# A change to a kernel

A Trainium2 kernel in raw Bass. Each change is traced through the code before it is run; then its result is given, and at the end why.

## The inputs

From the reference program:

~~~python
kernel_name = 'mk_conv_attn_hybrid_d4_conv_nhwc768_r4_341aa6'
~~~

The reference program's inputs, by name, type and shape:

~~~text
x: float32 [8, 16, 16, 192]
L0_conv_norm1_w: float32 [192]
L0_conv_norm1_b: float32 [192]
L0_conv_qkv_w: float32 [192, 576]
L0_conv_qkv_b: float32 [576]
L0_conv_proj_w: float32 [192, 192]
L0_conv_proj_b: float32 [192]
L0_conv_rel_pos_h: float32 [27, 16]
L0_conv_rel_pos_w: float32 [27, 16]
L0_conv_norm2_w: float32 [192]
L0_conv_norm2_b: float32 [192]
L0_conv_fc1_w: float32 [192, 768]
L0_conv_fc1_b: float32 [768]
L0_conv_fc2_w: float32 [768, 192]
L0_conv_fc2_b: float32 [192]
L1_conv_w1: float32 [2, 8, 24, 24]
L1_conv_w2: float32 [2, 8, 24, 24]
L1_conv_b1: float32 [2, 8, 24]
L1_conv_b2: float32 [2, 8, 24]
L2_attn_Wqkv: float32 [192, 576]
L2_attn_bqkv: float32 [576]
L2_attn_Wo: float32 [192, 192]
L2_attn_bo: float32 [192]
L2_attn_Wconv: float32 [12, 1, 33, 1]
L2_ffn_router_w: float32 [8, 192]
L2_ffn_w1: float32 [8, 512, 192]
L2_ffn_w2: float32 [8, 192, 512]
L3_attn_w_qkv: float32 [192, 576]
L3_attn_w_proj: float32 [192, 192]
L3_ffn_router_w: float32 [192, 8]
L3_ffn_w1: float32 [8, 192, 768]
L3_ffn_b1: float32 [8, 768]
L3_ffn_w2: float32 [8, 768, 192]
L3_ffn_b2: float32 [8, 192]
~~~

## The kernel

This version passes the check below. Parts that the changes do not touch are left out, as marked.

~~~python
import math
from contextlib import ExitStack, contextmanager
import concourse.bass as bass
from concourse import mybir
F32 = mybir.dt.float32
BF16 = mybir.dt.bfloat16
F16 = mybir.dt.float16
I32 = mybir.dt.int32
U32 = mybir.dt.uint32
ALU = mybir.AluOpType
ACT = mybir.ActivationFunctionType
AX = mybir.AxisListType
B, HH, WW, C = 8, 16, 16, 192
T = HH * WW
P = 128
NT = B * T // P
TI = T // P
NH, HD = 12, 16
# ... lines 19 to 22 left out
WQ = W0 // 2
EXT = T - W0
PADS = W0 - 4
# ... lines 26 to 33 left out
def free(ap, *dims):
    return bass.AP(tensor=ap.tensor, offset=ap.offset, ap=[list(ap.ap[0])] + [list(d) for d in dims])
def rows(ap, offset, *dims):
    return bass.AP(tensor=ap.tensor, offset=offset, ap=[list(d) for d in dims])
# ... lines 38 to 41 left out
    for (sem, _), value in zip(waits, values):
# ... lines 43 to 45 left out
class Stage:
    def __init__(self, nc, name):
        self.nc, self.name, self.ctx, self.used = nc, name, ExitStack(), []
    def __enter__(self):
        self.ctx.__enter__()
        return self
    def __exit__(self, *e):
        left = self.ctx.__exit__(*e)
        numbers = sorted(self.used)
        first = 0
        for k in range(1, len(numbers) + 1):
            if k == len(numbers) or numbers[k] != numbers[k - 1] + 1:
                self.nc.gpsimd.sem_clear(range(numbers[first], numbers[k - 1] + 1))
                first = k
        return left
    def sb(self, name, shape, dt=F32):
        return self.ctx.enter_context(self.nc.sbuf_tensor(f"{self.name}_{name}", shape, dt))
    def ps(self, name, shape=(P, 512), dt=F32):
        return self.ctx.enter_context(self.nc.psum_tensor(f"{self.name}_{name}", list(shape), dt))
    def sem(self, name):
        sem = self.ctx.enter_context(self.nc.semaphore(f"{self.name}_{name}"))
        self.used.append(sem.num)
        return sem
    def sems(self, names):
        return [self.sem(n) for n in names.split()]
    def block(self, drained=True):
        return self.ctx.enter_context(self.nc.Block(no_gpsimd_drain=not drained))
def carve(buf, **shapes):
    tiles, at = {}, 0
# ... lines 75 to 85 left out
        for dst, src in self.transfers:
# ... lines 87 to 91 left out
        self.nc, self.G, self.eps = st.nc, G, eps
# ... lines 93 to 95 left out
        self.parts_done, self.mv_done, self.pow_done, self.kept = st.sems("stat_parts stat_mv stat_pow stat_kept")
# ... lines 97 to 100 left out
        for sem, value in ready:
# ... lines 102 to 114 left out
    def __init__(self, st, G, weights=None, tiles=None):
        self.st, self.G, self.weights = st, G, weights
        self.xn, self.both = tiles or (st.sb("xn", [P, 2, TI, C]), st.sb("xT", [CH, 2, 2 * T]))
        self.xT = [self.both[:, :, u * T:(u + 1) * T] for u in range(2)]
        self.psT = [st.ps(f"psT{u}") for u in range(2)]
# ... lines 120 to 124 left out
            nc.vector.tensor_scalar(self.xn[:, u, t, :], self.G["X"][:, bass.ds(k, 1), :].rearrange("p a c -> p (a c)"),
                                    self.G["MEAN"][:, bass.ds(k, 1)], self.G["RSTD"][:, bass.ds(k, 1)],
                                    ALU.subtract, ALU.mult).then_inc(self.normed, 1)
# ... lines 128 to 133 left out
                mm = nc.tensor.transpose(ps[:, k, t * P:(t + 1) * P], self.xn[:, u, t, k * CH:(k + 1) * CH], self.G["ident"][:, :])
# ... lines 135 to 164 left out
    def __init__(self, st, G, name, prt, dims, n=2, dmas=1, rests=(), lasting=None):
        self.G, self.n, self.unit = G, n, 16 * dmas
# ... lines 167 to 204 left out
    return bass.AP(tensor=base.tensor, offset=base.offset, ap=[list(d) for d in dims])
# ... lines 206 to 210 left out
def opening(nc, G, x, w, w_conv, consts, lasting):
    with Stage(nc, "l0q") as st:
        ROWS = HB * WS
        late = carve(G["early1"], W=(CH, 2, 3 * C), KF0=(CH, 2, T), KF1=(CH, 2, T))
        W, KF = late["W"], (late["KF0"], late["KF1"])
# ... lines 216 to 230 left out
        ident_in, w_in, b_in, vb_in, tables_in, taps_in, first_in, kb_in, kb_out = st.sems("ident_in w_in b_in vb_in tables_in taps_in first_in kb_in kb_out")
# ... lines 232 to 236 left out
        block = st.block()
# ... lines 238 to 372 left out
                nc.tensor.matmul(psE[:, 0:P], G["ident"][:, :], G["ident"][:, :], start=True, stop=True)
# ... lines 374 to 389 left out
                nc.tensor.matmul(psR[:, :], G["ident"][0:CH, :], QF[:, 0, c % 4 * 2 * T:(c % 4 + 1) * 2 * T], start=True, stop=True)
# ... lines 391 to 504 left out
GQ = 4
HG = NH // GQ
MROW = 3
# ... lines 508 to 513 left out
        self.G, self.out = G, out
        self.XN = st.sb("XN", [P, NT, C])
        self.xT = [st.sb(f"xT{u}", [CH, 2, T]) for u in range(2)]
        self.psL = st.ps("psL")
        self.normed, self.turned, self.xT_done, self.l_mm = st.sems("normed turned xT_done l_mm")
        self.x_kept, self.x_out, self.xn_kept = st.sems("x_kept x_out xn_kept")
    def normalise(self, nc, i):
        G = self.G
        for k in range(TI * i, TI * (i + 1)):
            nc.vector.tensor_scalar(self.XN[:, k, :], G["X"][:, k, :], G["MEAN"][:, k:k + 1], G["RSTD"][:, k:k + 1], ALU.subtract, ALU.mult).then_inc(self.normed, 1)
# ... lines 524 to 528 left out
                mm = nc.tensor.transpose(ps[:, k, t * P:(t + 1) * P], self.XN[:, TI * i + t, k * CH:(k + 1) * CH], self.G["ident"][:, :])
# ... lines 530 to 545 left out
        X, xn = self.G["X"][:, tiles, :], self.G["xn3"]
# ... lines 547 to 561 left out
        M = [st.sb(f"M{k}", [MROW * GQ, W2], BF16) for k in range(2)]
# ... lines 563 to 568 left out
        V = G["VA"]
# ... lines 570 to 572 left out
        stack_in, rows_in = [st.sem(f"stack_in{k}") for k in range(ring)], [st.sem(f"rows_in{k}") for k in range(ring)]
        s_full, max_done, split, split_done, m_turned, m_copied = st.sems("s_full max_done split split_done m_turned m_copied")
        t_full, exp_done, av_done, o_copied, grouped, inverted, norm_done = st.sems("t_full exp_done av_done o_copied grouped inverted norm_done")
        o_turned, ot_done, y_full, x_added, ident_done, ones_done = st.sems("o_turned ot_done y_full x_added ident_done ones_done")
        block = st.block()
# ... lines 578 to 685 left out
                    mm = nc.tensor.transpose(psO[k % 2][:, c * P:(c + 1) * P], sums[k % 2][:, c * P:(c + 1) * P], G["ident"][:, :])
# ... lines 687 to 694 left out
                        mm = nc.tensor.transpose(ps[0:CH, c * P:(c + 1) * P], O[p % 2][:, c, a * CH:(a + 1) * CH], G["ident"][:, :])
# ... lines 696 to 713 left out
                nc.tensor.matmul(psS[0][:, 0:NH * 32], G["ident"][:, :], V[:, c, :, :].rearrange("p h d -> p (h d)"), start=True, stop=True)
# ... lines 715 to 826 left out
PKP = EXT * 2
# ... lines 828 to 845 left out
def window_attention(nc, G, w_out, transfers, lasting, mf):
    with Stage(nc, "l0a") as st:
# ... lines 848 to 857 left out
        M = [st.sb(f"M{k}", [MROW * GQ, W2], BF16) for k in range(2)]
# ... lines 859 to 864 left out
        VA, VE, VP = G["VA"], G["VE"], G["VP"]
# ... lines 866 to 868 left out
        stack_in, rows_in = [st.sem(f"stack_in{k}") for k in range(ring)], [st.sem(f"rows_in{k}") for k in range(ring)]
        s_full, max_done, split, split_done, m_turned, m_copied = st.sems("s_full max_done split split_done m_turned m_copied")
        t_full, exp_done, av_done, o_copied, grouped, inverted, norm_done = st.sems("t_full exp_done av_done o_copied grouped inverted norm_done")
# ... lines 872 to 874 left out
        block = st.block()
# ... lines 876 to 938 left out
                        nc.gpsimd.tensor_tensor(G["X"][:, :, :], G["X"][:, :, :], free(G["pb"][:, 0:1], [0, NT], [1, C]), ALU.add).then_inc(x_biased, 1)
# ... lines 940 to 943 left out
        def _(pe):
# ... lines 945 to 969 left out
            def turn_max(k):
# ... lines 971 to 977 left out
                for c in range(5):
                    n = PKP if c == 4 else WQ
                    at = W0 if c == 4 else A0[c // 2] + c % 2 * WQ
# ... lines 981 to 1029 left out
                    mm = nc.tensor.transpose(psO[k % 2][:, c * P:(c + 1) * P], sums[k % 2][:, c * P:(c + 1) * P], G["ident"][:, :])
# ... lines 1031 to 1038 left out
                        mm = nc.tensor.transpose(ps[0:CH, c * P:(c + 1) * P], O[p % 2][:, c, a * CH:(a + 1) * CH], G["ident"][:, :])
# ... lines 1040 to 1054 left out
                        nc.tensor.matmul(psB[:, 0:P], G["ident"][0:CH, :], G["QF"][:, 0, 0:P], start=True, stop=True)
# ... lines 1056 to 1122 left out
        def _(dve):
            dve.wait_ge(zeroed, 2)
            def maxima(n, s):
# ... lines 1126 to 1129 left out
                if j < 2:
                    mx = nc.vector.tensor_reduce(nmax[k % 2][0:WQ, 2 * j:2 * (j + 1), s], psS[item % 2][0:WQ, 0:2 * W0].rearrange("p (t k) -> p t k", t=2),
                                                 AX.X, ALU.max, negate=True)
                else:
                    mx = nc.vector.tensor_reduce(nmax[k % 2][0:PKP, 4:5, s], psS[item % 2][0:PKP, 0:PKP + PADS].rearrange("p (t k) -> p t k", t=1),
# ... lines 1135 to 1169 left out
        self.nc, self.G, self.st = st.nc, G, st
# ... lines 1171 to 1199 left out
        for W in (self.W1, self.W2):
            self.nc.gpsimd.tensor_scalar(W[:, :, 0, :], W[:, :, 2, :], -1.0, None, ALU.mult).then_inc(self.negated, 1)
    def constant_rows(self):
        R, V = CH + 1, self.nc.vector
# ... lines 1204 to 1226 left out
        for sem, value in ready:
# ... lines 1228 to 1252 left out
        V, std, var, rstd = self.nc.vector, self.std, self.var, self.rstd
# ... lines 1254 to 1276 left out
        self.nc, self.G = st.nc, G
        self.xn = G["spare_xn"].rearrange("p (t c) -> p t c", t=4)
        self.xT = G["spare_xT"].rearrange("p (k n) -> p k n", k=2)
# ... lines 1280 to 1297 left out
def l0_mlp(nc, G, w, gn, w_next, mf):
    with Stage(nc, "l0m") as st:
        NP, W2 = B // 2, 2 * T
        W1, b1, Wd, b2 = (G["mlp"][n] for n in ("W1", "b1", "W2", "b2"))
        xn, xT = [mf.xn, st.sb("xn1", [P, 4, 2 * P])], [mf.xT, st.sb("xT1", [P, 2, W2])]
        normed, turned, xT_done = mf.normed, mf.turned, mf.xT_done
        hT = [st.sb(f"hT{b}", [P, MF, W2]) for b in range(2)]
        psT = [st.ps(f"psT{k}") for k in range(2)]
        psH = [st.ps(f"psH{k}") for k in range(4)]
        psY = [st.ps(f"psY{k}") for k in range(2)]
        h_mm, h_done, y_full, x_added, x_biased = st.sems("h_mm h_done y_full x_added x_biased")
        xw_out, permuted, x_in = st.sems("xw_out permuted x_in")
# ... lines 1310 to 1376 left out
        def _(act):
# ... lines 1378 to 1381 left out
            def hidden(p):
                if p >= 2:
                    act.wait_ge(y_full, 2 * (p - 1))
                for m in range(MF):
                    act.wait_ge(h_mm, MF * p + m // 2 * 2 + 2)
                    nc.scalar.activation(hT[p % 2][:, m, :], psH[(MF * p + m) % 4][:, :], ACT.Gelu, bias=b1[:, m:m + 1]).then_inc(h_done, 1)
# ... lines 1388 to 1434 left out
def l1_afno(nc, G, w, consts, transfers, gn, lf):
    with Stage(nc, "l1") as st:
# ... lines 1437 to 1446 left out
        psY = [st.ps(f"psY{u}") for u in range(2)]
        psM, psV = st.ps("psM"), st.ps("psV")
        xs_done, = st.sems("xs_done")
        f_mm, f_done, z1_mm, r_done, c1_done, z2_mm, zb_mm, low_done, c2_done, lowb_done, cb_done, y_mm, x_done = st.sems(
            "f_mm f_done z1_mm r_done c1_done z2_mm zb_mm low_done c2_done lowb_done cb_done y_mm x_done")
        early = Early(st, transfers)
        xw_out, permuted, x_in = st.sems("xw_out permuted x_in")
# ... lines 1454 to 1598 left out
        def _(dve):
# ... lines 1600 to 1602 left out
            def hidden(i, a):
                u = i % 2
                dve.wait_ge(r_done, 2 * i + a + 1)
                if i >= 2:
                    dve.wait_ge(z2_mm, i - 1)
                    dve.wait_ge(zb_mm, i // 2)
                V.tensor_tensor(C1[0:CH, a, :, u * NF:(u + 1) * NF], by_part(UP[u][:, a, :]), by_part(DN[u][:, a, :]), ALU.subtract).then_inc(c1_done, 1)
# ... lines 1610 to 1662 left out
LM = 16
SEG = T // LM
NG = 2 * B
def landmark_tiles(G, buf, w, consts):
    t = G["marks"] = carve(buf, W=(CH, 2, 3 * C), Wo=(CH + 1, 2, C), bones=(CH, CH), vb=(P, C), qkb=(CH, 4), hm=(CH, HB),
                           RW=(CH, 2, E), ones=(P, P), desc=(P, E), tiles_at=(P, SLOT_TILES), before=(P, E, E), steps=(P, NT))
# ... lines 1669 to 1671 left out
class LandmarkFront:
# ... lines 1673 to 1711 left out
    def project(self, bank, i, m0, done):
        W, xT = self.G["marks"]["W"], self.xT[i % 2]
# ... lines 1714 to 1721 left out
    def project_values(self, bank, i):
        W, xT = self.G["marks"]["W"], self.xT[i % 2]
# ... lines 1724 to 1747 left out
def l2_features(nc, G, w, consts, transfers, lf):
    with Stage(nc, "l2p") as st:
# ... lines 1750 to 1756 left out
        psT = [st.ps(f"psT{u}") for u in range(2)]
# ... lines 1758 to 1766 left out
        ident = G["ident"]
# ... lines 1768 to 1898 left out
        def _(dve):
# ... lines 1900 to 1930 left out
            def kept(i):
# ... lines 1932 to 1957 left out
def l2_inverse(nc, G, consts, spare):
    with Stage(nc, "l2i") as st:
        hm, bones = (G["marks"][n] for n in ("hm", "bones"))
        K2L, K3, MB = G["K2L"], G["K3"], G["MB"]
        mx, den, inv, K3C = st.sb("mx", [CH, NG]), st.sb("den", [CH, NG]), st.sb("inv", [CH, NG]), st.sb("K3C", [CH, NG, LM])
        K2, K2T, V0 = (st.sb(n, [CH, NG, CH]) for n in ("K2", "K2T", "V0"))
        WIDE = CH + LM
        U, U2, D = *(st.sb(n, [CH, NG, WIDE]) for n in ("U", "U2")), spare
# ... lines 1966 to 2028 left out
        def _(dve):
# ... lines 2030 to 2073 left out
            for b in range(NBK):
                dve.wait_ge(mb_mm, b + 1)
                nc.vector.tensor_tensor(of_heads(MB[:, gs(b), :]), free(ps[b][0:CH, 0:1], [LM, GB], [0, HB], [1, LM]), masks(GB), ALU.mult).then_inc(mb_done, 1)
# ... lines 2077 to 2079 left out
SLOT_TILES = -(-(2 * B * T + E * (P - 1)) // (2 * P)) * 2
CAP = B * T // E
def route_transfers(G, w_router, transposed, constants_too):
    t, consts = G["marks"], G["consts"]
    out = [(t["RW"][:, k, :], rows(w_router, k * CH, [1, CH], [C, E]) if transposed else w_router[k * CH:(k + 1) * CH, :]) for k in range(2)]
    if constants_too:
# ... lines 2086 to 2092 stand in the diff
        D = 2
        if top == 2:
            XN = st.sb("XN", [P, NT, C])
            xT = [st.sb(f"xT{u}", [CH, 2, T]) for u in range(2)]
# ... lines 2097 to 2100 left out
        RW, ones, desc, tiles_at, before, steps_of = (G["marks"][n] for n in ("RW", "ones", "desc", "tiles_at", "before", "steps"))
        tri, onesb, earlier, count, token = (G[n] for n in ("tri", "onesb", "earlier", "count", "token"))
        grid = lambda name, dt=F32: st.sb(name, [P, NT, E], dt)
        Z, W, EQ, RK = grid("Z"), grid("W"), grid("EQ"), grid("RK")
# ... lines 2105 to 2107 left out
        m, mx, best, den, top_p, drop = (small(n) for n in ("m", "mx", "best", "den", "top_p", "drop"))
# ... lines 2109 to 2116 left out
        psI, psU, psP, psTab = (st.ps(n) for n in ("psI", "psU", "psP", "psTab"))
        if top == 2:
            psT, psL = [st.ps(f"psT{u}") for u in range(2)], st.ps("psL")
            psO, psY = [psU, psP], [psTab, st.ps("psY1")]
        else:
            psL = front.psL
        normed, turned, xT_done, l_mm, kept = st.sems("normed turned xT_done l_mm kept")
# ... lines 2124 to 2133 stand in the diff
            if top == 2:
                sp.wait_ge(kept, 16 * B)
        @block.tensor
        def _(pe):
            def turn(i):
# ... lines 2139 to 2142 left out
                for t in range(TI):
                    for k in range(2):
                        mm = nc.tensor.transpose(ps[:, k, t * P:(t + 1) * P], XN[:, TI * i + t, k * CH:(k + 1) * CH], G["ident"][:, :])
                mm.then_inc(turned, 1)
            def logits(i):
                pe.wait_ge(xT_done, i + 1)
# ... lines 2149 to 2155 stand in the diff
                    pe.wait_ge(o_done, i - D + 1)
                for a in range(2):
                    mm = nc.tensor.matmul(psO[i % D][0:CH, a * T:(a + 1) * T], G["MB"][:, 2 * i + a, :], G["K1T"][:, a, i * T:(i + 1) * T], start=True, stop=True)
                mm.then_inc(o_mm, 1)
            def project(i):
                pe.wait_ge(o_done, i + 1)
                if i >= D:
                    pe.wait_ge(x_done, i - D + 1)
                else:
                    pe.wait_ge(o_ones, D)
# ... lines 2166 to 2170 left out
            for i in range(B + lag + 1 if top == 2 else 0):
# ... lines 2172 to 2174 left out
                    project(i - 1)
                if lag <= i < B + lag:
# ... lines 2177 to 2182 stand in the diff
            pe.wait_ge(tot_done, 1)
            nc.tensor.matmul(psP[:, 0:NT * E], TT[:, :], earlier[:, 0:NT * E], start=False, stop=True)
            nc.tensor.matmul(psP[:, NT * E:NT * E + E], TT[:, :], earlier[:, NT * E:], start=True, stop=True).then_inc(pre_mm, 1)
# ... lines 2186 to 2203 stand in the diff
                    step[0] += 1
                    ins.then_inc(pool_chain, 1)
# ... lines 2206 to 2208 left out
                then(nc.gpsimd.tensor_tensor(te_cmp[:], free(tiles_at[:, 0:1], [1, SLOT_TILES], [0, E]), free(ends[:, 0:1], [0, SLOT_TILES], [1, E]), ALU.subtract))
                then(nc.gpsimd.tensor_scalar(te_cmp[:], te_cmp[:], 0.0, None, ALU.is_ge))
                for n in (E // 2, E // 4, E // 8):
                    then(nc.gpsimd.tensor_tensor(te_cmp[:, :, 0:n], te_cmp[:, :, 0:n], te_cmp[:, :, n:2 * n], ALU.add))
# ... lines 2213 to 2218 stand in the diff
                step = [0]
                def then(ins):
# ... lines 2221 to 2226 left out
                then(nc.gpsimd.tensor_tensor(GR[:, :], top_p[:, :], TG[:, :, 1], ALU.subtract))
                then(nc.gpsimd.tensor_scalar(GR[:, :], GR[:, :], PIECE, None, ALU.mult))
# ... lines 2229 to 2234 stand in the diff
                act.wait_ge(turned, i + 1)
                if i >= 2:
                    act.wait_ge(l_mm, i - 1)
                nc.scalar.activation(xT[i % 2][:, :, :], psT[i % 2][0:CH, :].rearrange("p (k n) -> p k n", k=2), ACT.Copy).then_inc(xT_done, 1)
                act.dma_start(rows(G["xn"], i * T * row, [row, P], [P * row, TI], [1, C]), XN[:, TI * i:TI * (i + 1), :]).then_inc(kept, 16)
            act.wait_ge(shifted, 1)
            nc.scalar.activation(flat(Z), flat(Z), ACT.Exp).then_inc(exp_done, 1)
        @block.vector
        def _(dve):
            def normalise(i):
                dve.wait_ge(stats.kept, i + 3)
                for k in range(TI * i, TI * (i + 1)):
                    nc.vector.tensor_scalar(XN[:, k, :], G["X"][:, k, :], G["MEAN"][:, k:k + 1], G["RSTD"][:, k:k + 1], ALU.subtract, ALU.mult).then_inc(normed, 1)
            def with_conv(i):
                dve.wait_ge(o_mm, i + 1)
                if i >= D:
                    dve.wait_ge(y_mm, i - D + 1)
                nc.vector.tensor_tensor(XO[i % D][0:CH], psO[i % D][0:CH, :].rearrange("p (a n) -> p a n", a=2), G["CV"][:, :, i * T:(i + 1) * T], ALU.add).then_inc(o_done, 1)
            def residual(i):
                X = G["X"][:, TI * i:TI * (i + 1), :]
                dve.wait_ge(y_mm, i + 1)
                nc.vector.tensor_tensor(X, psY[i % D][:, 0:TI * C].rearrange("p (t c) -> p t c", t=TI), X, ALU.add).then_inc(x_done, 1)
                stats.vector(nc, dve, i, i % 2, (x_done, i + 1))
            if top == 2:
                for k in range(D):
                    nc.vector.memset(XO[k][CH:, 0, :], 1.0).then_inc(o_ones, 1)
                for i in range(B + 2):
                    if i < B:
                        with_conv(i)
                    if 1 <= i < B + 1:
# ... lines 2265 to 2300 stand in the diff
            ranks = psP[:, 0:NT * E].rearrange("p (t e) -> p t e", t=NT)
            dve.wait_ge(pre_mm, 1)
            if top == 2:
                link(V.tensor_tensor(over[:], free(psP[:, NT * E:NT * E + 1], [1, E], [0, NT]), free(steps_of[:, 0:1], [0, E], [1, NT]), ALU.is_gt))
                link(V.tensor_reduce(tl[:, :], over[:], AX.X, ALU.add))
                link(V.tensor_tensor(chosen[:], free(tl[:, 0:1], [0, E], [1, E]), before[:, :, :], ALU.mult))
                V.tensor_reduce(base[:, :], chosen[:], AX.X, ALU.add).then_inc(base_done, 1)
# ... lines 2308 to 2313 left out
            else:
# ... lines 2315 to 2319 left out
                link(V.tensor_tensor(SI[:, 0, :], best[:, :], drop[:, :], ALU.add))
            link(V.tensor_scalar(HI[:], SI[:], 7, None, ALU.arith_shift_right))
            link(V.tensor_scalar(LO[:], SI[:], P - 1, None, ALU.bitwise_and))
            n = top * NT
            V.tensor_tensor(OH[:], free(count[:, 0:1], [0, n], [1, TILES]), free(HI[:, 0, 0:1], [1, n], [0, TILES]), ALU.is_equal).then_inc(hot_done, 1)
# ... lines 2325 to 2333 stand in the diff
                    else:
                        dve.wait_ge(pieces_done, 1)
                        V.tensor_tensor(OHT[:].rearrange("p t (w n) -> p t w n", w=WAYS), free(OH[:, 0, 0:1], [TILES, NT], [0, WAYS], [1, TILES]), free(TG[:, 0, 0:1], [WAYS, NT], [1, WAYS], [0, TILES]), ALU.mult).then_inc(hot_done, 1)
            if top == 2:
# ... lines 2338 to 2341 left out
            if top == 2:
                V.tensor_copy(G["tab"][:, :], tab).then_inc(slots_done, 1)
                link(V.tensor_scalar(te[:, :], tab, 0.0, -1.0 - B * T, ALU.is_gt, ALU.mult))
                link(V.tensor_tensor(te[:, :], tab, te[:, :], ALU.add))
                V.tensor_scalar(G["token_at"][:, :], te[:, :], float(B * T), float(B * T - 1), ALU.add, ALU.min).then_inc(slots_done, 1)
# ... lines 2347 to 2354 left out
class ExpertWeights:
    def __init__(self, nc, G, w1t, w2t):
        self.nc, self.G, self.w1t, self.w2t = nc, G, w1t, w2t
    def __call__(self, st):
        self.w_in, = st.sems("w_in")
        return self
    def sync(self, sp):
        half = E * FI // 2
        for j in range(2):
            for p0, count, k, c0 in SPLIT:
                sp.dma_start(self.G["W1T"][p0:p0 + count, k, j * half:(j + 1) * half], rows(self.w1t, c0 * E * FI + j * half, [E * FI, count], [1, half])).then_inc(self.w_in, 16)
            m = E * FI // P // 2
            sp.dma_start(self.G["W2T"][:, j * m:(j + 1) * m, :], rows(self.w2t, j * half * C, [C, P], [P * C, m], [1, C])).then_inc(self.w_in, 16)
        sp.wait_ge(self.w_in, 16 * 8)
RING = 4
def slots_of_pairs(eng, slot):
# ... lines 2371 to 2373 left out
    with eng.Fori(0, pairs // RING - 1) as q:
        for s in range(RING):
            slot(q, s, lambda ahead: True)
    for s in range(RING):
        slot(pairs // RING - 1, s, lambda ahead: s + ahead < RING)
# ... lines 2379 to 2385 stand in the diff
        HT = [[st.sb(f"HT{b}{t}", [P, NM, P]) for t in range(2)] for b in range(2)]
        Y = [st.sb(f"Y{r}", [P, 2, C]) for r in range(RING)]
        psX, psY = st.ps("psX"), st.ps("psY")
        psH = [[st.ps(f"psH{b}{t}") for t in range(2)] for b in range(2)]
        psT = [st.ps(f"psT{t}") for t in range(2)]
        x_in, y_out = rows_in, rows_out
# ... lines 2392 to 2394 left out
        W, gk, den = st.sb("W", [P, NT, E]), [st.sb(f"gk{k}", [P, NT]) for k in range(2)], st.sb("den", [P, NT])
        chain, placed = st.sems("chain placed")
        early = Early(st, transfers)
        block = st.block(drained=False)
# ... lines 2399 to 2407 left out
        def _(pool):
            at = lambda table, k: bass.IndirectOffsetOnAxis(ap=table[:, k:k + 1], axis=0)
            def fetch(p):
                pool.wait_ge(xt_mm, p + 1)
                for t in range(2):
                    pool.indirect_dma_start(out=X[p % RING][:, t, :], out_offset=None, in_=G["xn"], in_offset=at(G["token_at"], 2 * p + t)).then_inc(x_in[p % RING], 16)
            def put(p):
                pool.wait_ge(y_done, p + 3)
                for t in range(2):
# ... lines 2417 to 2423 stand in the diff
                if p + RING < PAIRS:
                    fetch(p + RING)
                put(p)
                if 2 <= p < PAIRS - 2:
                    pool.wait_ge(y_out[(p - 2) % RING], 32 * ((p - 2) // RING + 1))
                    pool.sem_inc(y_free, 1)
        @block.tensor
# ... lines 2431 to 2436 stand in the diff
                pe.wait_ge(xt_done, p + 1)
                for t in range(2):
                    nc.tensor.transpose(psX[:, t * P:(t + 1) * P], X[s % RING][:, t, 0:P], G["ident"][:, :])
                nc.tensor.transpose(psX[halves[0], 2 * P:3 * P], X[s % RING][:, 0, P:], G["ident"][:, :])
                mm = nc.tensor.matmul(psX[halves[1], 2 * P:3 * P], X[s % RING][:, 1, P:], G["ident"][:, :], start=True, stop=True)
# ... lines 2442 to 2516 left out
            def link(ins):
                steps[0] += 1
                ins.then_inc(chain, 1)
                dve.wait_ge(chain, steps[0])
# ... lines 2521 to 2543 left out
class AllExperts:
    def __init__(self, nc, ctx, w1, w2):
# ... lines 2546 to 2549 left out
        self.a_in = [self.st.sem(f"a_in{e}") for e in range(E)]
        self.b_in = [self.st.sem(f"b_in{e}") for e in range(E)]
# ... lines 2552 to 2560 left out
            self.load_second(sp, e)
    def load_first(self, sp, e):
# ... lines 2563 to 2579 stand in the diff
        TC = CAP // P
        @block.sync
# ... lines 2582 to 2588 left out
        def _(pool):
            at = lambda table, k: bass.IndirectOffsetOnAxis(ap=table[:, k:k + 1], axis=0)
            def fetch(e):
                if e >= D:
                    pool.wait_ge(r_done, TC * (e - D + 1))
                for t in range(TC):
                    pool.indirect_dma_start(out=X[e % D][:, t, :], out_offset=None, in_=G["xn3"], in_offset=at(G["token_at"], TC * e + t)).then_inc(x_in[e % D], 16)
            def put(e):
                for t in range(TC):
# ... lines 2598 to 2606 stand in the diff
                put(e)
                if e + D < E:
                    fetch(e + D)
            for b in range(2):
                pool.wait_ge(r_out[b], 16 * TC * (E // 2))
        @block.tensor
        def _(pe):
            def turn(e):
                b = e % 2
                pe.wait_ge(x_in[e % D], (e // D + 1) * 16 * TC)
# ... lines 2617 to 2622 left out
            def hidden(e):
                b = e % 2
                pe.wait_ge(xt_done, e + 1)
                pe.wait_ge(weights.a_in[e], 16)
                for k2 in range(H3):
                    at = H3 * e + k2
                    if at >= 2:
                        pe.wait_ge(h_done, at - 1)
                    bank = psH[at % 2]
                    for h in range(2):
                        m = 2 * k2 + h
                        nc.tensor.matmul(bank[h][:, 0:CAP], W1[e][:, 0, m * P:(m + 1) * P], XT[b][:, 0, :], start=True, stop=False)
                    for h, half in ((0, slice(0, HALF)), (1, slice(HALF, P))):
                        m = 2 * k2 + h
                        mm = nc.tensor.matmul(bank[h][:, 0:CAP], W1[e][half, 1, m * P:(m + 1) * P], XT[b][half, 1, :], start=False, stop=True)
                    mm.then_inc(h_mm, 1)
            def result_of(e):
                b = e % 2
                pe.wait_ge(h_done, H3 * (e + 1))
                pe.wait_ge(weights.b_in[e], 16)
                for t in range(TC):
                    if e >= 1:
                        pe.wait_ge(z_done, TC * (e - 1) + t + 1)
# ... lines 2646 to 2654 stand in the diff
                if e + 2 < E:
                    turn(e + 2)
                result_of(e)
        @block.scalar
        def _(act):
            def hidden(e):
                b = e % 2
                act.wait_ge(weights.a_in[e], 16)
                if e >= 2:
                    act.wait_ge(y_mm, TC * (e - 1))
                for k2 in range(H3):
                    at = H3 * e + k2
                    act.wait_ge(h_mm, at + 1)
                    for h in range(2):
                        m = 2 * k2 + h
                        ge = nc.scalar.activation(HT[b][:, m, :], psH[at % 2][h][:, 0:CAP], ACT.Gelu_apprx_tanh, bias=b1[e][:, m:m + 1])
                    ge.then_inc(h_done, 1)
# ... lines 2672 to 2717 left out
def combined_inputs(nc, G, eps, rows_out):
    with Stage(nc, "l3p") as st:
        W, VA = G["full"]["W"], G["VA"]
        Y = [[st.sb(f"Y{i}{k}", [P, TI, C]) for k in range(2)] for i in range(B)]
        KF, QF = ([st.sb(f"{n}{u}", [CH, 2, T]) for u in range(2)] for n in ("KF", "QF"))
# ... lines 2723 to 2882 left out
class Network:
# ... lines 2884 to 2892 left out
    def sb(self, ctx, **shapes):
        for name, shape in shapes.items():
            self.G[name] = ctx.enter_context(self.nc.sbuf_tensor(name, list(shape), F32))
# ... lines 2896 to 2913 left out
        l0_mlp(self.nc, self.G, self.part("L0_conv_"), gn, self.part("L1_conv_"), mf)
    def fourier(self, gn, lf):
# ... lines 2916 to 2928 stand in the diff
        G["tile_expert"] = alloc("tile_expert", SLOT_TILES, I32)
        G["token_at"] = alloc("token_at", SLOT_TILES, U32)
        G["result_of"] = alloc("result_of", SLOT_TILES, U32)
        G["tab"] = self.tail.enter_context(self.nc.sbuf_tensor("tab", [P, SLOT_TILES], F32))
# ... lines 2933 to 2940 left out
    def full_attention(self, rows_out, front):
        with ExitStack() as ctx:
            G = dict(self.G, VA=ctx.enter_context(self.nc.sbuf_tensor("Vall3", [P, NT, NH, 32], F32)))
            combined_inputs(self.nc, G, 1e-5, rows_out)
            full_attention(self.nc, G, 1e-5, front)
    def one_expert(self, out, front):
        nc, G = self.nc, self.G
        with ExitStack() as ctx:
# ... lines 2949 to 2971 stand in the diff
                front = LastRouterFront(across, net.G, flat_out)
                net.full_attention(rows_out, front)
                net.one_expert(flat_out, front)
# ... lines 2975 to 2994 left out
~~~

## The check

Each version is built for the chip and then run in the instruction-level simulator with its race detector on. The run must end, and the outputs must be finite and agree with the reference within bounds. A version can fail by a data race, a semaphore race, a deadlock, NaN or inf, wrong values, a read of memory that it has not written, or a refusal by the build. The simulator fills memory that was never written with NaN and refuses most reads of bytes that still belong to an earlier tile.

## Change 1, to the kernel above

~~~diff
--- before.py
+++ after.py
@@ -2086,7 +2086,14 @@
         out += [(t[name], consts[name]) for name in ("ones", "desc", "tiles_at", "before", "steps")]
         out += [(G[name][:, :], consts[name]) for name in ("tri", "onesb", "earlier", "count", "token")]
     return out
-def route(nc, G, name, top, side, front=None):
+def spare_rows(G, n, width):
+    return [G["spare_xn"][:, u * 2 * width:(u + 1) * 2 * width].rearrange("p (t c) -> p t c", t=2) for u in range(n)]
+def gather_rows(nc, X, src, table, k, row_in):
+    nc.gpsimd.indirect_dma_start(out=X, out_offset=None, in_=src, in_offset=bass.IndirectOffsetOnAxis(ap=table[:, k:k + 1], axis=0)).then_inc(row_in, 16)
+def dense(nc, G, bank, n):
+    for c in range(n):
+        nc.tensor.matmul(bank[:, :], G["ident"][:, :], G["X"][:].rearrange("p t c -> p (t c)")[:, 0:512], start=True, stop=True)
+def route(nc, G, name, top, side, first_in, front=None):
     with Stage(nc, name) as st:
         TILES = SLOT_TILES if top == 2 else B * T // P
         row = C
@@ -2124,10 +2131,12 @@
         exp_done, probs, imp_mm, tot_mm, tot_done, pre_mm, hot_done, low_done, tab_mm, chain, slots_done = st.sems(
             "exp_done probs imp_mm tot_mm tot_done pre_mm hot_done low_done tab_mm chain slots_done")
         picked, shifted, top_done, pool_chain, pieces_done, tiles_done, base_done = st.sems("picked shifted top_done pool_chain pieces_done tiles_done base_done")
+        inverted = st.sem("inverted")
         extra = side(st)
-        block = st.block()
+        block = st.block(drained=False)
         flat = lambda g: g[:].rearrange("p t e -> p (t e)")
-        logits_of = psL[:, 0:NT * E].rearrange("p (t e) -> p t e", t=NT)
+        logits_of = lambda at: (psL if at.start == 0 else psI)[:, at.start * E:at.stop * E].rearrange("p (t e) -> p t e", t=at.stop - at.start)
+        parts = (slice(0, TI * (B - 2)), slice(TI * (B - 2), NT)) if top == 2 else (slice(0, NT),)
         @block.sync
         def _(sp):
             extra.sync(sp)
@@ -2149,7 +2158,7 @@
                 for t in range(TI):
                     at = (TI * i + t) * E
                     for k in range(2):
-                        mm = nc.tensor.matmul(psL[:, at:at + E], xT[i % 2][:, k, t * P:(t + 1) * P], RW[:, k, :], start=(k == 0), stop=(k == 1))
+                        mm = nc.tensor.matmul((psL if i < B - 2 else psI)[:, at:at + E], xT[i % 2][:, k, t * P:(t + 1) * P], RW[:, k, :], start=(k == 0), stop=(k == 1))
                 mm.then_inc(l_mm, 1)
             def heads_out(i):
                 if i >= D:
@@ -2177,6 +2186,8 @@
                     turn(i - lag)
                 if i >= lag + 1:
                     logits(i - lag - 1)
+            idle = psT[0] if top == 2 else psI
+            dense(nc, G, idle, top)
             pe.wait_ge(picked, 1)
             nc.tensor.matmul(psU[:, 0:P], flat(MT), onesb[:, :], start=True, stop=True).then_inc(tot_mm, 1)
             nc.tensor.matmul(psP[:, 0:NT * E], tri[:, :], flat(MT), start=True, stop=False)
@@ -2186,18 +2197,28 @@
             if top == 2:
                 pe.wait_ge(probs, 1)
                 nc.tensor.matmul(psI[:, 0:NT * E], ones[:, :], flat(Pb), start=True, stop=True).then_inc(imp_mm, 1)
+                dense(nc, G, idle, 8)
+                pe.wait_ge(low_done, 1)
+                dense(nc, G, idle, 3)
+            else:
+                dense(nc, G, idle, 6)
             pe.wait_ge(hot_done, 2)
             for k in range(top):
+                if k:
+                    dense(nc, G, idle, 3)
                 pe.wait_ge(low_done, k + 1)
                 for t in range(NT):
                     mm = nc.tensor.matmul(psTab[:, 0:WAYS * TILES], OL[k][:, t, :], OHT[:, k * NT + t, :], start=(k == 0 and t == 0), stop=(k == top - 1 and t == NT - 1))
             mm.then_inc(tab_mm, 1)
+            dense(nc, G, idle, 5)
         if top == 2:
             @block.gpsimd
             def _(pool):
                 stats.init(pool)
                 for i in range(B):
                     stats.gpsimd(nc, pool, i, i % 2)
+                pool.wait_ge(inverted, 1)
+                nc.gpsimd.tensor_tensor(Pb[:], Z[:], free(den[:, 0:1], [1, NT], [0, E]), ALU.mult).then_inc(probs, 1)
                 pool.wait_ge(base_done, 1)
                 step = [0]
                 def then(ins):
@@ -2213,6 +2234,11 @@
                 then(nc.gpsimd.tensor_scalar(te_cmp[:, :, 0], te_cmp[:, :, 0], float(E - 1), None, ALU.min))
                 nc.gpsimd.tensor_copy(G["tile_expert"][:, :], te_cmp[:, :, 0]).then_inc(tiles_done, 1)
                 pool.wait_ge(tiles_done, 1)
+                pool.wait_ge(probs, 1)
+                pool.wait_ge(kept, 16 * B)
+                pool.wait_ge(slots_done, 2)
+                for t, X in enumerate(spare_rows(G, 1, C)[0][:, t, :] for t in range(2)):
+                    gather_rows(nc, X, G["xn"], G["token_at"], t, first_in)
         else:
             @block.gpsimd
             def _(pool):
@@ -2229,6 +2255,11 @@
                 then(nc.gpsimd.tensor_copy(TG[:, :, 2], GR[:, :]))
                 then(nc.gpsimd.tensor_tensor(GR[:, :], GR[:, :], TG[:, :, 2], ALU.subtract))
                 nc.gpsimd.tensor_scalar(TG[:, :, 3], GR[:, :], PIECE, None, ALU.mult).then_inc(pieces_done, 1)
+                pool.wait_ge(front.x_kept, 16 * (B // 2))
+                pool.wait_ge(front.xn_kept, 16 * (B // 2))
+                pool.wait_ge(slots_done, 1)
+                for t, X in enumerate(spare_rows(G, 1, 2 * C)[0][:, t, :] for t in range(2)):
+                    gather_rows(nc, X, G["xn3"], G["token_at"], t, first_in)
         @block.scalar
         def _(act):
             for i in range(B if top == 2 else 0):
@@ -2265,36 +2296,42 @@
                         residual(i - 1)
                     if i >= 2:
                         normalise(i - 2)
-            dve.wait_ge(*((l_mm, B) if top == 2 else (front.l_mm, B)))
             steps = [0]
             def link(ins):
                 steps[0] += 1
                 ins.then_inc(chain, 1)
                 dve.wait_ge(chain, steps[0])
             V = nc.vector
-            over_e = lambda v: free(v[:, 0:1], [1, NT], [0, E])
-            over_t = lambda v: free(v[:, 0:1], [0, NT], [1, E])
-            link(V.tensor_reduce(mx[:, :], logits_of, AX.X, ALU.max))
-            src, src_max = logits_of, mx
-            for k in range(top):
-                if k:
-                    link(V.scalar_tensor_tensor(RK[:], M[k - 1][:], -3e38, logits_of, ALU.mult, ALU.add))
-                    link(V.tensor_reduce(best[:, :], RK[:], AX.X, ALU.max))
-                    src, src_max = RK[:], best
-                link(V.tensor_tensor(EQ[:], src, over_e(src_max), ALU.is_equal))
-                link(V.tensor_tensor(W[:], EQ[:], over_t(desc), ALU.mult))
-                link(V.tensor_reduce(m[:, :], W[:], AX.X, ALU.max))
-                if top == 2:
-                    link(V.tensor_tensor(M[k][:], W[:], over_e(m), ALU.is_equal))
+            over_e = lambda v, t0=0, n=NT: free(v[:, t0:t0 + 1], [1, n], [0, E])
+            over_t = lambda v, n=NT: free(v[:, 0:1], [0, n], [1, E])
+            for at in parts:
+                dve.wait_ge(l_mm if top == 2 else front.l_mm, at.stop // TI)
+                t0, n = at.start, at.stop - at.start
+                link(V.tensor_reduce(mx[:, at], logits_of(at), AX.X, ALU.max))
+                src, src_max = logits_of(at), mx
+                for k in range(top):
+                    if k:
+                        link(V.scalar_tensor_tensor(RK[:, at], M[k - 1][:, at], -3e38, logits_of(at), ALU.mult, ALU.add))
+                        link(V.tensor_reduce(best[:, at], RK[:, at], AX.X, ALU.max))
+                        src, src_max = RK[:, at], best
+                    link(V.tensor_tensor(EQ[:, at], src, over_e(src_max, t0, n), ALU.is_equal))
+                    link(V.tensor_tensor(W[:, at], EQ[:, at], over_t(desc, n), ALU.mult))
+                    link(V.tensor_reduce(m[:, at], W[:, at], AX.X, ALU.max))
+                    if top == 2:
+                        link(V.tensor_tensor(M[k][:, at], W[:, at], over_e(m, t0, n), ALU.is_equal))
             if top == 2:
                 V.tensor_tensor(MT[:], M[0][:], M[1][:], ALU.add).then_inc(picked, 1)
             else:
                 V.tensor_tensor(MT[:], W[:], over_e(m), ALU.is_equal).then_inc(picked, 1)
-            V.tensor_tensor(Z[:], logits_of, over_e(mx), ALU.subtract).then_inc(shifted, 1)
+            for at in parts:
+                z = V.tensor_tensor(Z[:, at], logits_of(at), over_e(mx, at.start, at.stop - at.start), ALU.subtract)
+            z.then_inc(shifted, 1)
             dve.wait_ge(tot_mm, 1)
             V.tensor_copy(TT[:, :], psU[:, 0:P]).then_inc(tot_done, 1)
             dve.wait_ge(exp_done, 1)
             link(V.tensor_reduce(den[:, :], Z[:], AX.X, ALU.add))
+            if top == 2:
+                V.reciprocal(den[:, :], den[:, :]).then_inc(inverted, 1)
             if top == 1:
                 V.reciprocal(top_p[:, :], den[:, :]).then_inc(top_done, 1)
                 link(V.tensor_scalar(m[:, :], m[:, :], -float(CAP), float(CAP * E - 1), ALU.mult, ALU.add))
@@ -2325,9 +2362,6 @@
             for k in range(top):
                 V.tensor_tensor(OL[k][:], free(count[:, 0:1], [0, NT], [1, P]), free(LO[:, k, 0:1], [1, NT], [0, P]), ALU.is_equal).then_inc(low_done, 1)
                 if k == 0:
-                    if top == 2:
-                        link(V.reciprocal(den[:, :], den[:, :]))
-                        V.tensor_tensor(Pb[:], Z[:], over_e(den), ALU.mult).then_inc(probs, 1)
                     dve.wait_ge(hot_done, 1)
                     if top == 2:
                         V.tensor_tensor(OHT[:].rearrange("p (k t) n -> p k t n", k=top), OH[:].rearrange("p (k t) n -> p k t n", k=top), free(token[:, 0:1], [NT, top], [1, NT], [0, TILES]), ALU.mult).then_inc(hot_done, 1)
@@ -2379,7 +2413,7 @@
 def experts_any(nc, G, transfers, rows_in, rows_out):
     with Stage(nc, "l2e") as st:
         NM, PAIRS = FI // P, SLOT_TILES // 2
-        X = [st.sb(f"X{r}", [P, 2, C]) for r in range(RING)]
+        X = spare_rows(G, 2, C) + [st.sb(f"X{r}", [P, 2, C]) for r in range(2, RING)]
         XT = [st.sb(f"XT{b}", [P, 3, P]) for b in range(2)]
         H = [[st.sb(f"H{b}{t}", [P, FI]) for t in range(2)] for b in range(2)]
         W1R = [st.sb(f"W1R{b}", [P, FI]) for b in range(2)]
@@ -2417,7 +2451,7 @@
                     pool.indirect_dma_start(out=G["ys"], out_offset=at(G["result_of"], 2 * p + t), in_=Y[p % RING][:, t, :], in_offset=None,
                                             bounds_check=2 * B * T - 1, oob_is_err=False).then_inc(y_out[p % RING], 16)
             pool.sem_inc(y_free, RING)
-            for p in range(RING):
+            for p in range(1, RING):
                 fetch(p)
             pool.wait_ge(placed, 1)
             for p in range(PAIRS):
@@ -2431,6 +2465,7 @@
         def _(pe):
             for sem, k in ((xt_mm, RING), (xt_done, 1), (h_mm, 4), (h_done, 4), (ht_mm, 4), (ht_done, 2), (y_mm, 2), (y_done, 2)):
                 pe.sem_inc(sem, k)
+            dense(nc, G, psY, 3)
             def turn_tokens(q, s):
                 p = q * RING + s
                 pe.wait_ge(x_in[s % RING], (q + s // RING) * 32 + 32)
@@ -2563,17 +2598,17 @@
         sp.dma_start(self.A[e][:, :], self.w1[e]).then_inc(self.a_in[e], 16)
     def load_second(self, sp, e):
         sp.dma_start(self.B[e][:, :], self.w2[e]).then_inc(self.b_in[e], 16)
-def experts_each(nc, G, weights, out, front):
+def experts_each(nc, G, weights, out, x_in, front):
     with Stage(nc, "l3e") as st:
         two = lambda name, shape: [st.sb(f"{name}{b}", shape) for b in range(2)]
         D = 4
-        X = [st.sb(f"X{k}", [P, TI, 2 * C]) for k in range(D)]
+        X = spare_rows(G, 1, 2 * C) + [st.sb(f"X{k}", [P, TI, 2 * C]) for k in range(1, D)]
         XT, HT, Z, Y, R = two("XT", [P, 2, CAP]), two("HT", [P, MF, CAP]), two("Z", [P, TI, C]), two("Y", [P, TI, C]), two("R", [P, TI, C])
         gate, table = G["gate_at"], st.sb("table", [P, 1])
         W1, b1, W2, b2 = weights.W1, weights.b1, weights.W2, weights.b2
         psX, psY = [st.ps(f"psX{b}") for b in range(2)], [st.ps(f"psY{t}") for t in range(CAP // P)]
         psH = [[st.ps(f"psH{k}{h}") if (k, h) != (1, 1) else front.psL for h in range(2)] for k in range(2)]
-        x_in, r_out = [st.sem(f"x_in{k}") for k in range(D)], st.sems("r_out0 r_out1")
+        r_out = st.sems("r_out0 r_out1")
         xt_mm, xt_done, h_mm, h_done, y_mm, z_done, y_done, r_done = st.sems("xt_mm xt_done h_mm h_done y_mm z_done y_done r_done")
         H3 = MF // 2
         block = st.block()
@@ -2598,9 +2633,7 @@
                     pool.wait_ge(r_done, TC * e + t + 1)
                     pool.indirect_dma_start(out=out, out_offset=at(G["result_at"], TC * e + t), in_=R[e % 2][:, t, :], in_offset=None,
                                             bounds_check=B * T - 1, oob_is_err=False).then_inc(r_out[e % 2], 16)
-            pool.wait_ge(front.x_kept, 16 * (B // 2))
-            pool.wait_ge(front.xn_kept, 16 * (B // 2))
-            for e in range(D):
+            for e in range(1, D):
                 fetch(e)
             pool.wait_ge(front.x_out, 16 * (B // 2))
             for e in range(E):
@@ -2646,9 +2679,11 @@
                     for m in range(MF):
                         mm = nc.tensor.matmul(psY[t][:, 0:C], HT[b][:, m, t * P:(t + 1) * P], W2[e][:, m, :], start=(m == 0), stop=(m == MF - 1))
                     mm.then_inc(y_mm, 1)
+            dense(nc, G, psY[0], 3)
             turn(0)
+            dense(nc, G, psY[0], 2)
+            hidden(0)
             turn(1)
-            hidden(0)
             for e in range(E):
                 if e + 1 < E:
                     hidden(e + 1)
@@ -2916,13 +2951,13 @@
         G = self.G
         transfers = landmark_tiles(G, G["early0"], self.part("L2_attn_"), self.consts) + route_transfers(G, self.w["L2_ffn_router_w"], True, True)
         l1_afno(self.nc, G, self.part("L1_conv_"), self.consts, transfers, gn, lf)
-    def landmark_attention(self, lf):
+    def landmark_attention(self, lf, rows_in):
         nc, G, w = self.nc, self.G, self.part("L2_attn_")
         with ExitStack() as ctx:
             self.sb(ctx, K1T=(CH, 2, B * T), CV=(CH, 2, B * T), K3=(CH, NG, CH), K2L=(CH, NG, LM), MB=(CH, NG, CH))
             l2_features(nc, G, w, self.consts, full_tiles(G, G["early1"], self.w["L3_attn_w_qkv"], self.w["L3_attn_w_proj"]), lf)
             l2_inverse(nc, G, self.consts, carve(lf.toep.rearrange("p h n -> p (h n)"), D=(CH, NG, CH + LM))["D"])
-            route(nc, G, "l2r", 2, ExpertWeights(nc, G, self.w["w1t"], self.w["w2t"]))
+            route(nc, G, "l2r", 2, ExpertWeights(nc, G, self.w["w1t"], self.w["w2t"]), rows_in[0])
     def routing(self):
         G, alloc = self.G, lambda name, n, dt: self.ctx.enter_context(self.nc.sbuf_tensor(name, [P, n], dt))
         G["gates"] = [alloc(f"gate{k}", NT, F32) for k in range(2)]
@@ -2949,23 +2984,27 @@
             G["gate_at"] = ctx.enter_context(nc.sbuf_tensor("gate_at", [P, B * T // P], F32))
             G["result_at"] = ctx.enter_context(nc.sbuf_tensor("result_at", [P, B * T // P], U32))
             weights = AllExperts(nc, ctx, self.w["w13"], self.w["w23"])
-            route(nc, G, "l3r", 1, weights, front)
-            experts_each(nc, G, weights, out, front)
+            fetched = ctx.enter_context(Stage(nc, "l3x"))
+            x_in = [fetched.sem(f"x_in{k}") for k in range(4)]
+            route(nc, G, "l3r", 1, weights, x_in[0], front)
+            experts_each(nc, G, weights, out, x_in, front)
 def build(nc, w, consts, out):
     with ExitStack() as ctx:
         net = Network(nc, w, consts, ctx)
         mf = MlpFront(ctx.enter_context(Stage(nc, "l0f")), net.G)
         net.window_attention(mf)
         net.routing()
+        l2y = ExitStack()
+        between = l2y.enter_context(Stage(nc, "l2y"))
+        rows_in, rows_out = ([between.sem(f"{name}{r}") for r in range(RING)] for name in ("rows_in", "rows_out"))
         with Stage(nc, "l2g") as beyond:
             lf = LandmarkFront(beyond, net.G)
             with Stage(nc, "l1g") as across:
                 gn = FourierFront(across, net.G)
                 net.window_mlp(gn, mf)
                 net.fourier(gn, lf)
-            net.landmark_attention(lf)
-        with Stage(nc, "l2y") as between:
-            rows_in, rows_out = ([between.sem(f"{name}{r}") for r in range(RING)] for name in ("rows_in", "rows_out"))
+            net.landmark_attention(lf, rows_in)
+        with l2y:
             net.two_experts(rows_in, rows_out)
             with Stage(nc, "l3f") as across:
                 net.G["xn3"], flat_out = nc.dram_tensor("xn3", [B * T, 2 * C], F32).ap(), out.rearrange("b h w c -> (b h w) c")
~~~

### Trace

1. Hunks in order.
   - Helpers `spare_rows`, `gather_rows` and `dense` are added; `route` gains `first_in`.
   - `route`: semaphore `inverted`, `st.block(drained=False)`, `logits_of(at)` over `psL`/`psI`, and `parts`.
   - PE: logits of the last two images go to `psI`; `dense` fills run on `psT[0]` (top 2) or `psI` (top 1).
   - Pool: `Pb` moves from DVE to Pool, and two early gathers into `spare_xn` count on `first_in`.
   - DVE: selection runs per part, `Z` in parts, and the reciprocal of `den` comes earlier.
   - `experts_any`: X[0] and X[1] live in `spare_xn`, `fetch` starts at 1, `dense` on `psY`.
   - `experts_each`: X[0] in `spare_xn`, outer `x_in`, two waits moved, `dense` on `psY[0]`, `hidden(0)` before `turn(1)`.
   - `build`: `l2y` is entered earlier; `one_expert`: new stage `l3x`.

2. Logit split, top 2. NT=16, TI=2, B=8, so `parts` are tiles 0:12 and 12:16. Images 0..5 write `psL` columns 0..12E; images 6 and 7 write `psI` columns 12E..16E. `logits_of` reads `psL` for start 0, otherwise `psI[:, 12E:16E]`. The indices agree.
   The waits are `l_mm` at 12//2=6 and 16//2=8. While DVE reads `psL` after 6, of the two logit banks the PE writes only `psI`, a different bank. For top 1, `slice(0, NT)` reads `front.psL` after `front.l_mm` 8, as before.

3. Selection operands. `over_e(src_max, t0, n)` starts at column t0 with [1,n],[0,E]; for part 2 that is t0=12, n=4, matching `EQ[:, at]`. `over_t(desc, n)` repeats the E values n times. `scalar_tensor_tensor` has only one PSUM input, and so does the `Z` subtraction. Each dependent step is wrapped in `link`. `MT` is formed after both parts, from full `M[0]` and `M[1]`. Values are the same as before.

4. `Z` is now written by two DVE instructions with `shifted` only on the second. Can ACT read the first part early? The Trainium skill describes the VectorE queue as strict FIFO, and a held or unheld follower still trails it in the pipeline. Both write the same start quadrant. The kernel uses a last-of-several increment on ACT as well (`ge.then_inc(h_done, 1)`). How the detector treats DVE in particular is not printed, so a small residual doubt stays.

5. `psI` reuse. The importance matmul `psI[:, 0:NT*E]` comes after `pe.wait_ge(probs, 1)`. Could it overwrite logits DVE has yet to read? `probs` comes from Pool after `inverted`, which follows `dve.wait_ge(exp_done, 1)`, which follows ACT's wait on `shifted`, after the last logit read. The chain orders it.

6. `dense` on `psT[0]`. Its last reader is ACT's copy of image 6. `logits(7)` waits `xT_done` 8, so both copies are finished before the first fill. The fill covers 512 fp32, one bank. It reads `X` columns 0..511, tiles 0, 1 and part of 2, last written by `residual(0)` and `residual(1)`; the PE has passed `xT_done` 8, which depends through normalisation on those. With top 1, `psI` has no printed other user and `idle` is that bank.

7. `Pb` on Pool. All of `Pb`, `Z` and `den` are SBUF tiles, so Pool may touch them. `den` is written by the linked reduce, then reciprocal with `inverted`; Pool waits for 1. The removed DVE pair carried the old `link`, and its replacement depends on `link` of the reduce. Whether left-out lines between use `den` uninverted is unseen; for top 2 no printed line does.
   Cycle check: the PE issues `pre_mm` before waiting `probs`; Pool waits `inverted` before `base_done`; DVE reaches `inverted` needing only `tot_mm` and `exp_done`. No cycle.

8. Early gather, top 2. Before gathering, Pool waits `kept` 128 (the full count of eight DMAs of 16), and `slots_done` 2, reached by the `tab` copy and the `token_at` write. Both source rows and index table are complete. Destinations are `spare_xn` columns 0:192 and 192:384. In `experts_any`, `spare_rows(G, 2, C)[0]` is columns 0:384 split t=2: the same bytes. The extent needed is 768 columns; `xn1`, the sibling of `mf.xn`, has 4·256=1024, consistent with enough width. Other hidden aliases of `spare_xn` cannot be read.

9. Counts. Two gathers give 32 on `rows_in[0]`. The PE's first wait for s=0 is 0·32+32=32. `fetch` then runs for 1, 2, 3; pair 4 is fetched later, raising slot 0 to 64, matching q=1. The skipped `fetch(0)` only waited `xt_mm` 1, which guarded slot reuse. Nothing is lost.

10. Undrained block. Does a gather outlive memory it uses? It writes persistent `spare_xn` and reads persistent `token_at`; its semaphore belongs to `l2y`, not cleared by `l2r`'s exit. Pool's last compute work is covered by `tiles_done`, `probs` and, in top 1, `slots_done`, whose producer follows `pieces_done`. The statistics work is consumed by `normalise` through `stats.kept`.

11. Top 1. The waits on `front.x_kept` and `front.xn_kept` move earlier on the same Pool queue, so later fetches keep them. `slots_done` 1 is assumed to mark `token_at`; that line is left out. The destination is 2·384=768 columns, equal to X[0] in `experts_each`. `x_in[0]` reaches 32 = 16·TC with two gathers. X[1] of the earlier stage overlaps these bytes, but its readers ended with stage `l2e`.

12. PE reorder in `experts_each`. `hidden(0)` waits `xt_done` 1, `a_in[0]`, then `h_done` for its later banks. ACT's `hidden(0)` waits `h_mm` only. A cycle would need transposes of expert 1 to be copied before `hidden(0)`; printed ACT code shows only `hidden` and the rest is left out, so it is not found. The fills on `psY[0]` precede `result_of(0)` on the same PE queue, whose first matmul has `start=True`. In `experts_any`, `psY` is filled before any real result, and Pool's `y_done` threshold of p+3 against a preload of 2 implies the offset is accounted for.

13. Stage nesting. `l2y` opens before `l2g` and closes after it, last in first out. `rows_in` is not cleared between the gather and its wait. `l3x` is the innermost entry of its `ctx`, and clears after `experts_each`'s drained block. Its four semaphores replace the four formerly inside `l3e`.

14. Weighing. No printed line gives a certain fault. The riskiest new access is the gather into `spare_xn` crossing the undrained block; it is closed by `pool.wait_ge(slots_done, 2)` before it and the PE's 32 count after it. Remaining doubts are the left-out copy order in `experts_each` and hidden users of `spare_xn`. The forecast is that the version should pass.

Verdict before the run: it passes the check (chance of passing: 76 in 100).

### Result

The version passed the check. It also gave the right result on a Trainium2 chip.

## Why change 1 passed

A near version failed with a data race:

~~~text
PsumBankConflict: PSUM bank conflict (core 0): DVE READ(l2r_psL) and the earlier PE WRITE(l2r_psL) both use PSUM bank 6, partitions 0-31, and nothing orders them: the earlier instruction is PE instruction #3286 and engine DVE is only synchronized with PE instructions through #3278.
Prior Instruction I-7855 :  PE Matmult out=[dt.float32@l2r_psL_set+104:[[512, 128], [1, 8]]] in=[dt.float32@early0_set+1842:[[2896, 96], [1, 8]], dt.float32@l2r_xT0_set+384:[[512, 96], [1, 128]]] start_tensor_calc=False stop_tensor_calc=True tile_size=(128, 128) tile_position=(0, 0)  update:S[l2r_l_mm]++1
[cut]
~~~

From that version to this one:

~~~diff
--- before.py
+++ after.py
@@ -2136,5 +2136,6 @@
         block = st.block(drained=False)
         flat = lambda g: g[:].rearrange("p t e -> p (t e)")
-        logits_of = psL[:, 0:NT * E].rearrange("p (t e) -> p t e", t=NT)
+        logits_of = lambda at: (psL if at.start == 0 else psI)[:, at.start * E:at.stop * E].rearrange("p (t e) -> p t e", t=at.stop - at.start)
+        parts = (slice(0, TI * (B - 2)), slice(TI * (B - 2), NT)) if top == 2 else (slice(0, NT),)
         @block.sync
         def _(sp):
@@ -2158,5 +2159,5 @@
                     at = (TI * i + t) * E
                     for k in range(2):
-                        mm = nc.tensor.matmul(psL[:, at:at + E], xT[i % 2][:, k, t * P:(t + 1) * P], RW[:, k, :], start=(k == 0), stop=(k == 1))
+                        mm = nc.tensor.matmul((psL if i < B - 2 else psI)[:, at:at + E], xT[i % 2][:, k, t * P:(t + 1) * P], RW[:, k, :], start=(k == 0), stop=(k == 1))
                 mm.then_inc(l_mm, 1)
             def heads_out(i):
@@ -2304,13 +2305,12 @@
             over_e = lambda v, t0=0, n=NT: free(v[:, t0:t0 + 1], [1, n], [0, E])
             over_t = lambda v, n=NT: free(v[:, 0:1], [0, n], [1, E])
-            for images in ((B - 2, B) if top == 2 else (B,)):
-                dve.wait_ge(l_mm if top == 2 else front.l_mm, images)
-                t0 = 0 if images != B or top == 1 else TI * (B - 2)
-                n, at = TI * images - t0, slice(t0, TI * images)
-                link(V.tensor_reduce(mx[:, at], logits_of[:, at], AX.X, ALU.max))
-                src, src_max = logits_of[:, at], mx
+            for at in parts:
+                dve.wait_ge(l_mm if top == 2 else front.l_mm, at.stop // TI)
+                t0, n = at.start, at.stop - at.start
+                link(V.tensor_reduce(mx[:, at], logits_of(at), AX.X, ALU.max))
+                src, src_max = logits_of(at), mx
                 for k in range(top):
                     if k:
-                        link(V.scalar_tensor_tensor(RK[:, at], M[k - 1][:, at], -3e38, logits_of[:, at], ALU.mult, ALU.add))
+                        link(V.scalar_tensor_tensor(RK[:, at], M[k - 1][:, at], -3e38, logits_of(at), ALU.mult, ALU.add))
                         link(V.tensor_reduce(best[:, at], RK[:, at], AX.X, ALU.max))
                         src, src_max = RK[:, at], best
@@ -2324,5 +2324,7 @@
             else:
                 V.tensor_tensor(MT[:], W[:], over_e(m), ALU.is_equal).then_inc(picked, 1)
-            V.tensor_tensor(Z[:], logits_of, over_e(mx), ALU.subtract).then_inc(shifted, 1)
+            for at in parts:
+                z = V.tensor_tensor(Z[:, at], logits_of(at), over_e(mx, at.start, at.stop - at.start), ALU.subtract)
+            z.then_inc(shifted, 1)
             dve.wait_ge(tot_mm, 1)
             V.tensor_copy(TT[:, :], psU[:, 0:P]).then_inc(tot_done, 1)
~~~

The easiest place to break is the early start of expert selection. DVE begins part one after `l_mm` reaches 6 (`at.stop // TI` = 12 // 2) while PE still has images 6 and 7 to write.

The near version kept all logits in `psL`. Its message names PE I-7855 writing `l2r_psL` at element 104 = 13·8, so E = 8 and tile 13. The `xT0` operand at 384 is k = 1, t = 1: the last matmul of image 6, the one that raises `l_mm`. DVE was ordered only through #3278. The DVE instruction is not named; likely it is a read from the first part. The columns are disjoint (0..95 against 104..111), but the bank is one.

The Trainium skill's PSUM page states the rule, and the message applies it: different engines must be ordered per bank and quadrant, not per address.

Here `(psL if i < B - 2 else psI)` sends images 6 and 7 to another full 2 KiB bank. `logits_of` reads it only after `l_mm` 8, and `Z` is subtracted per part. The later importance matmul into `psI` waits for `probs`, which follows `inverted`, `exp_done` and `shifted`, incremented after the last logit read.

The trace in hindsight. Step 2 decided it: PE "writes only `psI`, a different bank" is the line the near version lacked, and step 5 closed the reuse of `psI`. One statement in step 12 is false: ACT's `hidden(0)` does not wait on `h_mm` only, since `act.wait_ge(weights.a_in[e], 16)` stands before it; that wait is on a weight DMA, so the step's conclusion about a cycle does not change. Step 14 named the gather as riskiest; the near run shows the bank split was also a live risk, which step 2 had already closed. Steps 7, 8, 11 and 12 rested partly on left-out lines: later uses of `den`, other users of `spare_xn`, the top 1 `slots_done` producer, the copy order in `experts_each`. The pass settles these for the checker, and also step 4's doubt about `shifted` standing only on the second `Z` write; the chip run gave the right result, though it does not prove each ordering.

To carry over. When a change lets VectorE start on part of a PSUM result while TensorE still produces the rest, check that the unfinished part lies in another bank (or quadrant); disjoint columns are not enough.
